# A change to a kernel

A Trainium2 kernel in raw Bass. Each change is traced through the code before it is run; then its result is given, and at the end why.

## The inputs

The reference program's inputs, by name, type and shape:

~~~text
x: float32 [8192, 128]
adj: float32 [8192, 8192]
L0_gnn_W: float32 [128, 128]
L0_ffn_gate_w: float32 [128, 8]
L0_ffn_gate_b: float32 [8]
L0_ffn_W1: float32 [8, 128, 256]
L0_ffn_b1: float32 [8, 256]
L0_ffn_W2: float32 [8, 256, 128]
L0_ffn_b2: float32 [8, 128]
L1_gnn_weight: float32 [256, 128]
L1_gnn_bias: float32 [128]
L1_ffn_Wg: float32 [128, 8]
L1_ffn_bg: float32 [8]
L1_ffn_W1: float32 [8, 128, 256]
L1_ffn_b1: float32 [8, 256]
L1_ffn_W2: float32 [8, 256, 128]
L1_ffn_b2: float32 [8, 128]
~~~

## The kernel

This version passes the check below. Parts that the changes do not touch are left out, as marked.

~~~python
from contextlib import ExitStack
import numpy as np
import concourse.bass as bass
from concourse import mybir
F32 = mybir.dt.float32
F32R = mybir.dt.float32r
ALU = mybir.AluOpType
ACT = mybir.ActivationFunctionType
AX = mybir.AxisListType
P = 128
N = 8192
D = 128
E = 8
H = 256
TOPK = 2
PW = 1024
NP = N // PW
JB = N // P
TT = PW // P
CH = 512
CT = CH // P
NC = PW // CH
RING = 4
WIDE = 2 * RING
WT = 2 * E * H // PW
UNITS = NC * E
LEAD = 3
LN_EPS = 1e-5
W_AT = 2 * RING
W_IN = (0, NP + 1)
ROW_TILES = NP * TT * 8
def schedule(kind, tiles=JB, lead=0):
    at = {}
    def put(pos, *what):
        at.setdefault(pos, []).append(what)
    def front(s, c, spread=(2, 4, 6, 9, 12, 15, 17, 20, 24)):
        put(s - 1, "own_sum", 1, c)
        for step, what in zip(spread, ("own_turn", "graph_out", "moments", "normalise", "turn", "gate",
                                       "softmax", "choose", "weights_turn")):
            put(s + step, what, 1, c)
    def units(s, spacing, back, c):
        for e in range(E):
            put(s + int(spacing * e), "unit", back, c, e)
            put(s + int(spacing * (e + 1)), "second", back, c, e)
    def next_y(s, p, c):
        for i in range(3):
            put(s + (2 if kind == "finish" else 4) * i, f"next{i + 1}", p, c)
    if kind in ("steady", "finish"):
        put(-1, "save", 2, 0)
        put(-1 if kind == "finish" else 2, "add", 2, 0)
    if kind == "second":
        front(0, 0)
        front(32, 1)
        units(31, 4, 1, 0)
    if kind == "steady":
        front(2, 0)
        units(-1, 4, 2, 1)
        put(32, "save", 2, 1)
        put(35, "add", 2, 1)
        if tiles < JB:
            next_y(38, (JB - tiles) // TT - 2, 0)
            next_y(50, (JB - tiles) // TT - 2, 1)
        front(35, 1)
        units(31, 4, 1, 0)
    if kind == "finish":
        front(0, 0, range(2, 20, 2))
        front(10, 1, range(2, 20, 2))
        units(-1, 1.5, 2, 1)
        units(19, 1.5, 1, 0)
        units(31, 1.5, 1, 1)
        for pos, back, c in ((11, 2, 1), (31, 1, 0), (43, 1, 1)):
            put(pos, "save", back, c)
            put(pos + (0 if back == 2 else 1), "add", back, c)
        if tiles:
            for pos, p, c in ((14, NP - 2, 0), (20, NP - 2, 1), (34, NP - 1, 0), (46, NP - 1, 1)):
                next_y(pos, p, c)
    if kind == "first":
        for k, stages in AFTER.items():
            for name, c in stages:
                put(k if k != CLOSE else 4 if name == "sum_cols" else -1, name, 0, c)
    for stages in at.values():
        stages.sort(key=lambda w: ORDER.index(w[0]) if w[0] in ORDER else len(ORDER))
    slots = [-1 - -(JB * (k + 1) // tiles) for k in range(tiles)]
    if not tiles:
        yield ("acc", 1, 0)
    for pos in range(-1, JB + lead):
        for k in range(tiles):
            if slots[k] == pos:
                yield ("tile", JB - tiles + k)
                if k == 0 and kind != "first":
                    yield ("acc", 1, 0)
        if pos < JB - 1:
            yield from at.get(pos - (lead if tiles else 0), ())
        elif pos == JB - 1:
            for late in range(pos - (lead if tiles else 0), JB):
                yield from at.get(late, ())
def ahead(tiles):
    return LEAD * JB // max(tiles, 1) if tiles else 0
ORDER = ("unit", "second", "save", "add")
CLOSE = RING - 1
AFTER = {CLOSE: (("sum_hi", 0), ("sum_lo", 0), ("sum_cols", 0), ("saved", 0)), 6: (("close", 0),),
         8: (("degrees_root", 0),), 9: (("degrees", 0), ("next1", 0)), 10: (("next_root", 0),), 15: (("next2", 0),),
         17: (("next_hi", 0),), 23: (("next3", 0), ("next1", 1)), 24: (("next_root", 1),), 31: (("next2", 1),),
         33: (("next_hi", 1),), 39: (("next3", 1), ("low_out", 0)), 43: (("low_out", 1),), 47: (("low_add", 0),),
         51: (("low_add", 1),)}
def by_pool(jb):
    return jb % 5 % 2 == 0
def row_pass(p):
    rows = [[("row", t, c) for c in range(p, NP)] for t in range(TT)]
    cols = [[("col", jb) for jb in range(t * p, (t + 1) * p)] for t in range(TT)]
    if p == 1:
        return sum(rows, []) + sum(cols, [])
    return sum((r + c for r, c in zip(rows, cols)), [])
def index(G, jb):
    if isinstance(G, int) and G < NP:
        return LOW + sum(JB - q * TT for q in range(G)) + jb - G * TT
    return G * JB + jb
LOW = sum(p * TT for p in range(NP))
class Steps:
    def __init__(self, eng, sem):
        self.eng, self.sem, self.done, self.shift = eng, sem, 0, None
    def loop(self, var, first, per, times):
        self.shift, self.start, self.per, self.times = (var - first) * per, self.done, per, times
    def end_loop(self):
        assert self.done == self.start + self.per, (self.done - self.start, self.per)
        self.done, self.shift = self.start + self.per * self.times, None
    def wait(self, ins):
        ins.then_inc(self.sem, 1)
        self.done += 1
        self.eng.wait_ge(self.sem, self.done if self.shift is None else self.shift + self.done)
def two_layers(nc, x, adj_rows, adj_cols, w_gnn0, w_gnn1_own, w_gnn1_agg, bias_gnn1, w_experts,
               b1, b2, w_gate, b_gate, ident_in, select_in, below_in, out):
    ctx = ExitStack()
    with ctx:
        def sb(name, shape, dt=F32):
            return ctx.enter_context(nc.sbuf_tensor(name, shape, dt))
        def sem(name):
            return ctx.enter_context(nc.semaphore(name))
        xs = sb("xs", [P, JB, D])
        y_hi = sb("y_hi", [P, JB, D], F32R)
        y_lo = sb("y_lo", [P, JB, D], F32R)
        raw = sb("raw", [P, RING, PW])
        a_hi = sb("a_hi", [P, RING, PW], F32R)
        a_lo = sb("a_lo", [P, RING, PW], F32R)
        with nc.sbuf_tensor("early", [P, WIDE - RING, PW], F32) as early:
            pass
        w_hi = sb("w_hi", [P, WT, PW], F32R)
        w_lo = sb("w_lo", [P, WT, PW], F32R)
        xn = sb("xn", [P, TT, D])
        xt_hi = sb("xt_hi", [P, NC, CH], F32R)
        xt_lo = sb("xt_lo", [P, NC, CH], F32R)
        act = sb("act", [P, 2, CH])
        g_hi = sb("g_hi", [P, 2, CH], F32R)
        g_lo = sb("g_lo", [P, 2, CH], F32R)
        acc_s = sb("acc_s", [P, NC, CH])
        cmp_gt = sb("cmp_gt", [P, CT, E, E])
        cmp_eq = sb("cmp_eq", [P, CT, E, E])
        turn = sb("turn", [P, CT, D])
        cw_t = sb("cw_t", [2 * E, NC, CH], F32R)
        wg0 = sb("wg0", [P, D])
        wg1_agg = sb("wg1_agg", [P, D])
        wg1_own_hi = sb("wg1_own_hi", [P, D], F32R)
        wg1_own_lo = sb("wg1_own_lo", [P, D], F32R)
        bias1 = sb("bias1", [P, D])
        ident = sb("ident", [P, P])
        gate = sb("gate", [P, 2 * E])
        gate_hi = sb("gate_hi", [P, 2 * E], F32R)
        gate_lo = sb("gate_lo", [P, 2 * E], F32R)
        gate_b = sb("gate_b", [P, 2 * E])
        eb1 = sb("eb1", [P, 2, 2 * E])
        eb2_hi = sb("eb2_hi", [2 * E, 2, D], F32R)
        eb2_lo = sb("eb2_lo", [2 * E, 2, D], F32R)
        ones = sb("ones", [P, 1], F32R)
        select = sb("select", [2 * E, E])
        select_r = sb("select_r", [2 * E, E], F32R)
# ... lines 176 to 196 left out
        acc = ctx.enter_context(nc.psum_tensor("acc", [P, NC, CH], F32))
        hid = ctx.enter_context(nc.psum_tensor("hid", [P, 2, CH], F32))
        cwb = ctx.enter_context(nc.psum_tensor("cwb", [P, CH], F32))
        yps = ctx.enter_context(nc.psum_tensor("yps", [P, CH], F32))
        mix = ctx.enter_context(nc.psum_tensor("mix", [P, NC, CH], F32))
# ... lines 202 to 217 left out
        a_used = sem("a_used")
        y_made = sem("y_made")
        y_hi_made = sem("y_hi_made")
        y_lo_made = sem("y_lo_made")
        acc_saved = sem("acc_saved")
        xn_made = sem("xn_made")
        xt_psum = sem("xt_psum")
# ... lines 225 to 235 left out
        cwb_psum = sem("cwb_psum")
        hid_psum = sem("hid_psum")
        gelu_made = sem("gelu_made")
        scaled = sem("scaled")
# ... lines 240 to 261 left out
        LATER = NP - 1
        def turns(G, layer, again, c):
            return G * NC + c if layer == 0 else NC * NP + (G - NP) * 2 * NC + 2 * c + again
        def tile_use(G, jb):
            before = ROW_TILES * RING // WIDE - LOW
            if not isinstance(G, int) or (G, jb) >= (W_IN[0], W_AT):
                before += WT
            if not isinstance(G, int) or (G, jb) >= (W_IN[1], W_AT):
                before += WT
            return (before + index(G, jb)) // RING if isinstance(G, int) \
                else G * (JB // RING) + (before + jb) // RING
        def panel(t, G, layer, n=TT, first=0):
            if isinstance(G, int):
                a = (G - layer * NP) * TT + first
                return t[:, a:a + n]
            return t[:, bass.ds((G - layer * NP) * TT + first, n)]
        passes = [row_pass(p) for p in range(NP)]
        summed = {}
# ... lines 280 to 290 left out
        def col_sums(p, c):
            return hid[:, c] if p % 2 == 0 else (cwb, yps)[c][:]
        def cw_bank(e, tail):
            return acc[:, 0] if tail and e % 2 else cwb[:]
        def pooled_by(p):
            return max(n for (q, _), n in pooled.items() if q <= p)
        def wait_freed(eng, p, item):
            what, *n = item
            if what == "col":
                eng.wait_ge(a_lo_made, index_low(p, n[0]) + 1)
                if by_pool(n[0]):
                    eng.wait_ge(col_added, pooled[p, n[0]])
            else:
                by_act, count = summed[(p, *n)]
                eng.wait_ge(row_sum_act if by_act else row_sum_dve, count)
        def wide(k):
            s = k % WIDE
            return raw[:, s] if s < RING else early[:, s - RING]
        def index_low(p, jb):
            return sum(q * TT for q in range(p)) + jb
# ... lines 311 to 323 left out
            def weight_tiles(layer):
                for i in range(WT):
                    sp.wait_ge(a_lo_made, index(W_IN[layer], W_AT + i) - RING + 1)
                    sp.dma_start(raw[:, i], w_experts[layer, i]).then_inc(landed[i], 16)
# ... lines 328 to 351 left out
            sp.wait_ge(stored, 16 * NP * NC)
        @block.tensor
        def _(pe):
            def three(o, l_hi, l_lo, r_hi, r_lo, start, stop):
                pe.matmul(o, l_hi, r_hi, start=start, stop=False)
                pe.matmul(o, l_hi, r_lo, start=False, stop=False)
                return pe.matmul(o, l_lo, r_hi, start=False, stop=stop)
            def product(jb, first, last):
                s = jb % RING
                for hi_or_lo, left in ((a_hi, y_hi), (a_lo, y_hi), (a_hi, y_lo)):
                    for c in range(NC):
                        mm = pe.matmul(acc[:, c], left[:, jb], hi_or_lo[:, s, c * CH:(c + 1) * CH],
                                       start=(first and hi_or_lo is a_hi and left is y_hi),
                                       stop=(last and left is y_lo))
                mm.then_inc(a_used, 1)
            def low_tile(p, jb):
                if jb == 0 and p > 1:
                    pe.wait_ge(acc_saved, p - 1)
                    pe.wait_ge(deg_made, p - 1)
                if jb % CT == 0:
                    pe.wait_ge(y_lo_made, jb // CT + 1)
                pe.wait_ge(a_lo_made, index_low(p, jb) + 1)
                for part in () if by_pool(jb) else (a_hi, a_lo):
                    for c in range(NC):
                        pe.matmul(col_sums(p, c), ones[:].broadcast_to([P, P]), part[:, jb % RING, c * CH:(c + 1) * CH],
                                  start=(jb == 1 and part is a_hi), stop=False)
                product(jb, jb == 0, jb == p * TT - 1)
            def sum_cols(p):
                pe.wait_ge(sum_lo_made, p)
                for part in (xt_hi, xt_lo):
                    for c in range(NC):
                        mm = pe.matmul(col_sums(p, c), ones[:].broadcast_to([P, P]), part[:, c],
                                       start=False, stop=(part is xt_lo))
                mm.then_inc(col_sums_psum, 1)
            def tile(G, layer, jb, first_panel):
                first = jb == (G * TT if layer == 0 else 0)
                if first:
                    pe.wait_ge(acc_saved, G + LATER)
                if first_panel and jb % CT == 0:
                    pe.wait_ge(y_lo_made, layer * NP * NC + jb // CT + 1)
                pe.wait_ge(a_lo_made, index(G, jb) + 1)
                product(jb, first, jb == JB - 1)
            def low_out(n, c):
                pe.wait_ge(acc_saved, n + 1)
                if n > 0:
                    pe.wait_ge(low_added, (n - 1) * NC + c + 1)
                for t in range(CT):
                    mm = pe.matmul(mix[:, c, t * P:(t + 1) * P], acc_s[:, c, t * P:(t + 1) * P], wg0[:],
                                   start=True, stop=True)
                mm.then_inc(graph_psum, 1)
            def bank_free(G, c):
                if isinstance(G, int) and G == 0:
                    pe.wait_ge(low_added, (LATER - 1) * NC + c + 1)
                else:
                    pe.wait_ge(out_added, (G - 1) * NC + c + 1)
            def turn_chunk(G, layer, again, c):
                if layer == 1 and not again:
                    bank_free(G, c)
                pe.wait_ge(xn_made, turns(G, layer, again, c) + 1)
                for t in range(CT):
                    mm = pe.transpose(mix[:, c, t * P:(t + 1) * P], xn[:, c * CT + t], ident[:])
                mm.then_inc(xt_psum, 1)
            def graph_out(G, layer, c):
                pe.wait_ge(acc_saved, G + 1 + LATER)
                if layer == 0:
                    bank_free(G, c)
                if layer == 1:
                    pe.wait_ge(xt_lo_made, turns(G, 1, 0, c) + 1)
                for t in range(CT):
                    o = mix[:, c, t * P:(t + 1) * P]
                    col = slice(t * P, (t + 1) * P)
                    if layer == 1:
                        pe.matmul(o, xt_hi[:, c, col], wg1_own_hi[:], start=True, stop=False)
                        pe.matmul(o, xt_hi[:, c, col], wg1_own_lo[:], start=False, stop=False)
                        pe.matmul(o, xt_lo[:, c, col], wg1_own_hi[:], start=False, stop=False)
                    mm = pe.matmul(o, acc_s[:, c, col], (wg1_agg if layer else wg0)[:],
                                   start=(layer == 0), stop=True)
                mm.then_inc(graph_psum, 1)
            def gates(G, layer, c):
                pe.wait_ge(xt_lo_made, turns(G, layer, layer, c) + 1)
                ge = slice(layer * E, (layer + 1) * E)
                for t in range(CT):
                    col = slice(t * P, (t + 1) * P)
                    mm = three(mix[:, c, t * E:(t + 1) * E], xt_hi[:, c, col], xt_lo[:, c, col],
                               gate_hi[:, ge], gate_lo[:, ge], True, True)
                mm.then_inc(gate_psum, 1)
            def weights_turn(G, c):
                pe.wait_ge(cw_made, G * NC + c + 1)
                for t in range(CT):
                    mm = pe.transpose(mix[0:2 * E, c, t * P:(t + 1) * P], cw_pair[:, t].bitcast(F32), ident[:])
                mm.then_inc(cwt_psum, 1)
            def unit(G, layer, c, e, tail):
                u = G * UNITS + c * E + e
                bank = cw_bank(e, tail)
                if e == 0:
                    pe.wait_ge(cwt_made, G * NC + c + 1)
                    if isinstance(G, int) and G == layer * NP and c == 0:
                        pe.wait_ge(w_lo_made, (layer + 1) * WT)
                if not (isinstance(G, int) and G == 0 and c + e == 0):
                    pe.wait_ge(scaled, u * 2 - (2 if tail else 0))
                pe.matmul(bank, select_r[:, e:e + 1].broadcast_to([2 * E, P]), cw_t[:, c],
                          start=True, stop=True).then_inc(cwb_psum, 1)
                for half in range(2):
                    if not (isinstance(G, int) and G == 0 and c + e == 0):
                        pe.wait_ge(gelu_made, (u - 1) * 2 + half + 1)
                    col = e * H + half * P
                    three(hid[:, half], w_hi[:, col // PW, col % PW:col % PW + P],
                          w_lo[:, col // PW, col % PW:col % PW + P], xt_hi[:, c], xt_lo[:, c],
                          True, True).then_inc(hid_psum, 1)
            def second(G, layer, c, e):
                if e == 0:
                    if not (isinstance(G, int) and G == 0 and c == 0):
                        pe.wait_ge(y_saved, G * NC + c)
                    pe.matmul(yps[:], eb2_hi[:, layer], cw_t[:, c], start=True, stop=False)
                    pe.matmul(yps[:], eb2_lo[:, layer], cw_t[:, c], start=False, stop=False)
                for half in range(2):
                    v = (G * UNITS + c * E + e) * 2 + half
                    col = (e * 2 + half) * D
                    l_hi = w_hi[:, WT // 2 + col // PW, col % PW:col % PW + D]
                    l_lo = w_lo[:, WT // 2 + col // PW, col % PW:col % PW + D]
                    pe.wait_ge(g_hi_made, v + 1)
                    pe.matmul(yps[:], l_hi, g_hi[:, half], start=False, stop=False)
                    pe.matmul(yps[:], l_lo, g_hi[:, half], start=False, stop=False)
                    pe.wait_ge(g_lo_made, v + 1)
                    pe.matmul(yps[:], l_hi, g_lo[:, half], start=False,
                              stop=(e == E - 1 and half == 1)).then_inc(y_done, 1)
            def add(G, c):
                pe.wait_ge(y_saved, G * NC + c + 1)
                for t in range(CT):
                    mm = pe.transpose(mix[:, c, t * P:(t + 1) * P], turn[:, t], ident[:])
                mm.then_inc(out_psum, 1)
            def run(G, kind, layer, e_layer, tiles=JB, first_panel=False):
                for what, *n in schedule(kind, tiles):
                    if what == "tile":
                        tile(G, layer, n[0], first_panel)
                        continue
                    back, c, *e = n
                    if what == "sum_cols":
                        sum_cols(NP - 1)
                    elif what == "low_out":
                        low_out(LATER - 1, c)
                    elif what == "own_turn" and e_layer == 1:
                        turn_chunk(G - back, 1, 0, c)
                    elif what == "graph_out":
                        graph_out(G - back, e_layer, c)
                    elif what == "turn":
                        turn_chunk(G - back, e_layer, e_layer, c)
                    elif what == "gate":
                        gates(G - back, e_layer, c)
                    elif what == "weights_turn":
                        weights_turn(G - back, c)
                    elif what == "unit":
                        unit(G - back, e_layer, c, *e, not tiles)
                    elif what == "second":
                        second(G - back, e_layer, c, *e)
                    elif what == "add":
                        add(G - back, c)
            pe.wait_ge(consts_lo, 1)
            for p in range(NP):
                for k, (what, *n) in enumerate(passes[p]):
                    if what == "col":
                        low_tile(p, n[0])
                    for stage, c in AFTER.get(k, ()) if p > 1 else ():
                        if stage == "sum_cols":
                            sum_cols(p - 1)
                        elif stage == "low_out":
                            low_out(p - 2, c)
            run(0, "first", 0, 0, first_panel=True)
            run(1, "second", 0, 0, JB - TT)
            for G in range(2, NP):
                run(G, "steady", 0, 0, JB - G * TT)
            run(NP, "finish", 1, 0, first_panel=True)
            run(NP + 1, "second", 1, 1)
            with pe.Fori(NP + 2, 2 * NP) as G:
                run(G, "steady", 1, 1)
            run(2 * NP, "finish", 1, 1, tiles=0)
        @block.scalar
        def _(sc):
            def copy(o, i):
                return nc.scalar.activation(o, i, ACT.Copy)
            sc.wait_ge(consts_in, 16 * len(consts))
            copy(select_r[:], select[:])
            for full, hi, _ in splits:
                ins = copy(hi[:], full[:])
            ins.then_inc(consts_hi, 1)
            def next_y(count, p, layer, half):
                sc.wait_ge(y_made, count + 1)
                if layer == 1:
                    sc.wait_ge(a_used, index(p - NP, (p - NP + 1) * TT - 1) + 1)
                copy(panel(y_hi, p, layer, CT, half * CT), turn[:]).then_inc(y_hi_made, 1)
            def save_low(n):
                sc.wait_ge(a_used, sum(q * TT for q in range(n + 2)))
                if n > 0:
                    sc.wait_ge(graph_psum, n * NC)
                copy(acc_s[:], acc[:]).then_inc(acc_saved, 1)
            def sum_hi(p):
                sc.wait_ge(col_added, pooled_by(p))
                copy(xt_hi[:].rearrange("p c n -> p (c n)"), added).then_inc(sum_hi_made, 1)
            def high(full, s, use, at, used):
                sc.wait_ge(landed[s], (use + 1) * 16)
                if used is not None:
                    sc.wait_ge(a_used, used)
                copy(a_hi[:, at], full).then_inc(a_hi_made, 1)
            for p in range(NP):
                for k, (what, *n) in enumerate(passes[p]):
                    s, use = k % WIDE, (p * JB + k) // WIDE
                    if what == "col":
                        i = index_low(p, n[0])
                        high(wide(k), s, use, i % RING, i - RING + 1 if i >= RING else None)
                    elif summed[(p, *n)][0]:
                        if n[0] == 0 and p > 1:
                            sc.wait_ge(deg_made, p - 1)
                        sc.wait_ge(landed[s], (use + 1) * 16)
                        nc.scalar.activation(wide(k), wide(k), ACT.Copy,
                                             accum_out=sums[:, p % 2, n[0], n[1]:n[1] + 1]).then_inc(row_sum_act, 1)
                    for stage, half in AFTER.get(k, ()):
                        if stage == "sum_hi" and p > 1:
                            sum_hi(p - 1)
                        elif stage == "saved" and p > 1:
                            save_low(p - 2)
                        elif stage == "next_hi" and p > 0:
                            next_y((p - 1) * NC + half, p - 1, 0, half)
            def weights(layer):
                for i in range(WT):
                    n = tile_use(W_IN[layer], W_AT) - 1
                    if layer == 0 and i == 0:
                        sc.wait_ge(a_lo_made, LOW)
                        sc.wait_ge(row_sum_dve, len(summed) // 2)
                        sc.wait_ge(col_added, len(pooled))
                    sc.wait_ge(landed[i], (n + 1) * 16)
                    copy(w_hi[:, i], raw[:, i]).then_inc(w_hi_made, 1)
            def tile(G, jb):
                if isinstance(G, int) and G in W_IN and jb == W_AT:
                    weights(W_IN.index(G))
                high(raw[:, jb % RING], jb % RING, tile_use(G, jb), jb % RING, index(G, jb) - RING + 1)
            def turned(G, layer, again, c):
                sc.wait_ge(xt_psum, turns(G, layer, again, c) + 1)
                copy(xt_hi[:, c], mix[:, c]).then_inc(xt_hi_made, 1)
            def unit(G, layer, c, e):
                start = isinstance(G, int) and G == 0 and c + e == 0
                for half in range(2):
                    v = (G * UNITS + c * E + e) * 2 + half
                    sc.wait_ge(hid_psum, v + 1)
                    if not start:
                        sc.wait_ge(g_lo_made, v - 1)
                    b = (layer, e * 2 + half)
                    nc.scalar.activation(act[:, half], hid[:, half], ACT.Gelu,
                                         bias=eb1[:, b[0], b[1]:b[1] + 1]).then_inc(gelu_made, 1)
                for half in range(2):
                    v = (G * UNITS + c * E + e) * 2 + half
                    sc.wait_ge(scaled, v + 1)
                    if not start:
                        sc.wait_ge(y_done, v - 1)
                    copy(g_hi[:, half], act[:, half]).then_inc(g_hi_made, 1)
            nexts = NP * NC
            def save(G, c, last):
                sc.wait_ge(y_done, (G * UNITS + (c + 1) * E) * 2)
                if last is not None:
                    sc.wait_ge(y_lo_made, last)
                if not (isinstance(G, int) and G == 0 and c == 0):
                    sc.wait_ge(out_psum, G * NC + c)
                copy(turn[:].rearrange("p t d -> p (t d)"), yps[:]).then_inc(y_saved, 1)
            def run(G, kind, layer, e_layer, tiles=JB):
                nonlocal nexts
                for what, *n in schedule(kind, tiles, ahead(tiles)):
                    if what == "tile":
                        tile(G, n[0])
                        continue
                    back, c, *e = n
                    if what == "acc":
                        sc.wait_ge(a_used, index(G - 1, JB - 1) + 1)
                        if isinstance(G, int) and G == 1:
                            sc.wait_ge(graph_psum, LATER * NC)
                        copy(acc_s[:], acc[:]).then_inc(acc_saved, 1)
                    elif what == "own_turn" and e_layer == 1:
                        turned(G - back, 1, 0, c)
                    elif what == "turn":
                        turned(G - back, e_layer, e_layer, c)
                    elif what == "gate" and e_layer == 0:
                        q = (G - back) * NC + c
                        sc.wait_ge(logits_made, q + 1)
                        nc.scalar.activation(pr[:], lg[:], ACT.Exp).then_inc(exp_made, 1)
                    elif what == "weights_turn":
                        q = (G - back) * NC + c
                        sc.wait_ge(cwt_psum, q + 1)
                        copy(cw_t[:, c], mix[0:2 * E, c]).then_inc(cwt_made, 1)
                    elif what == "unit":
                        unit(G - back, e_layer, c, *e)
                    elif what == "save":
                        save(G - back, c, nexts if e_layer == 0 else None)
                    elif what == "next2" and kind != "first":
                        next_y(nexts, NP + back, 1, c)
                        nexts += 1
                    elif what == "next_hi":
                        next_y((NP - 1) * NC + c, NP - 1, 0, c)
                    elif what == "sum_hi":
                        sum_hi(NP - 1)
                    elif what == "saved":
                        save_low(LATER - 1)
            run(0, "first", 0, 0)
            run(1, "second", 0, 0, JB - TT)
            for G in range(2, NP):
                run(G, "steady", 0, 0, JB - G * TT)
            run(NP, "finish", 1, 0)
            run(NP + 1, "second", 1, 1)
            with sc.Fori(NP + 2, 2 * NP) as G:
                run(G, "steady", 1, 1)
            run(2 * NP, "finish", 1, 1, tiles=0)
        @block.gpsimd
        def _(pool):
            def root(t, n, made, done, count):
                pool.wait_ge(made, count + 1)
                nc.gpsimd.tensor_tensor(t[:, 0:n], t[:, 0:n], minus_half[:, 0:n], ALU.pow).then_inc(done, 1)
            def after(stage, p, half):
                if stage == "degrees_root":
                    root(deg, TT, deg_made, deg_rooted, p)
                elif stage == "next_root":
                    root(n_rstd, CT, next_var, next_rstd, p * NC + half)
            def add_col(p, k, jb):
                if jb == 0:
                    if p > 1:
                        pool.wait_ge(sum_lo_made, p - 1)
                    nc.gpsimd.memset(added, 0.0).then_inc(col_cleared, 1)
                    pool.wait_ge(col_cleared, p)
                else:
                    pool.wait_ge(col_added, pooled[p, jb] - 1)
                pool.wait_ge(landed[k % WIDE], ((p * JB + k) // WIDE + 1) * 16)
                nc.gpsimd.tensor_tensor(added, added, wide(k), ALU.add).then_inc(col_added, 1)
            def rank_of(q):
                pool.wait_ge(compared, q + 1)
                eq = cmp_eq[:].rearrange("p t a b -> p t (a b)")
                nc.gpsimd.tensor_tensor(eq, eq, below[:].unsqueeze(1).broadcast_to([P, CT, E * E]),
                                        ALU.mult).then_inc(pool_step, 1)
                pool.wait_ge(pool_step, q + 1)
                nc.gpsimd.tensor_tensor(cmp_gt[:], cmp_gt[:], cmp_eq[:], ALU.add).then_inc(rank_made, 1)
            def unit(G, c, e):
                for half in range(2):
                    pool.wait_ge(g_hi_made, (G * UNITS + c * E + e) * 2 + half + 1)
                    nc.gpsimd.tensor_tensor(g_lo[:, half], act[:, half], g_hi[:, half].bitcast(F32),
                                            ALU.subtract).then_inc(g_lo_made, 1)
            def next_low(i):
                pool.wait_ge(y_hi_made, NP * NC + i + 1)
                y = slice(i * CT, (i + 1) * CT)
                nc.gpsimd.tensor_tensor(y_lo[:, y], turn[:], y_hi[:, y].bitcast(F32),
                                        ALU.subtract).then_inc(y_lo_made, 1)
            def run(G, kind, tiles=JB):
                for what, *n in schedule(kind, tiles, ahead(tiles)):
                    if what == "tile":
                        continue
                    back, c, *e = n
                    if what == "moments":
                        root(rstd, CT, token_var, token_rstd, (G - back) * NC + c)
                    elif what == "softmax":
                        rank_of((G - back) * NC + c)
                    elif what == "unit":
                        unit(G - back, c, *e)
                    elif what == "next3":
                        next_low(back * NC + c)
                    elif what == "next1":
                        root(n_rstd, CT, next_var, next_rstd, NP * NC + back * NC + c)
            nc.gpsimd.memset(minus_half[:], -0.5).then_inc(half_set, 1)
            pool.wait_ge(half_set, 1)
            for p in range(NP):
                for k, (what, *n) in enumerate(passes[p]):
                    if what == "col" and by_pool(n[0]):
                        add_col(p, k, n[0])
                    for stage, half in AFTER.get(k, ()) if p > 0 else ():
                        after(stage, p - 1, half)
            for k in sorted(AFTER):
                for stage, half in AFTER[k]:
                    after(stage, NP - 1, half)
            run(1, "second", JB - TT)
            for G in range(2, NP):
                run(G, "steady", JB - G * TT)
            run(NP, "finish")
            run(NP + 1, "second")
            with pool.Fori(NP + 2, 2 * NP) as G:
                run(G, "steady")
            run(2 * NP, "finish", tiles=0)
        @block.vector
        def _(ve):
            v = nc.vector
            steps = Steps(ve, dve_step)
            steps.wait(v.memset(ones[:].bitcast(F32), 1.0))
            ve.wait_ge(consts_hi, 1)
            for full, hi, lo in splits:
                ins = v.tensor_tensor(lo[:], full[:], hi[:].bitcast(F32), ALU.subtract)
            ins.then_inc(consts_lo, 1)
            ve.wait_ge(x_in, 16)
            def moments(p, layer, first, n, st, m, r, var_sem):
                v.memset(pad[:], 0.0)
                for t in range(n):
                    ins = v.bn_stats(st[:, t], panel(xs, p, layer, 1, first + t).rearrange("p o d -> p (o d)"))
                steps.wait(ins)
                v.memset(pad[:], 0.0)
                for t in range(n):
                    ins = v.bn_aggr(m[:, t], st[:, t])
                steps.wait(ins)
                v.tensor_scalar(r[:, 0:n], m[:, 0:n, 1], LN_EPS, None, ALU.add).then_inc(var_sem, 1)
            def next1(p, layer, half):
                moments(p, layer, half * CT, CT, n_stats, n_mv, n_rstd, next_var)
            def next2(count, p, layer, half, scale):
                ve.wait_ge(next_rstd, count + 1)
                if count > 0:
                    ve.wait_ge(y_lo_made, count)
                if scale:
                    steps.wait(v.tensor_tensor(n_rstd[:], n_rstd[:],
                                               (d_is[:, half * CT + p * TT:half * CT + p * TT + CT] if isinstance(p, int)
                                                else d_is[:, bass.ds(p * TT + half * CT, CT)]), ALU.mult))
                for t in range(CT):
                    ins = v.tensor_scalar(turn[:, t], panel(xs, p, layer, 1, half * CT + t).rearrange("p o d -> p (o d)"),
                                          n_mv[:, t, 0:1], n_rstd[:, t:t + 1], ALU.subtract, ALU.mult)
                ins.then_inc(y_made, 1)
            def next3(count, p, layer, half):
                ve.wait_ge(y_hi_made, count + 1)
                v.tensor_tensor(panel(y_lo, p, layer, CT, half * CT), turn[:],
                                panel(y_hi, p, layer, CT, half * CT).bitcast(F32),
                                ALU.subtract).then_inc(y_lo_made, 1)
            def degrees(p):
                ve.wait_ge(deg_rooted, p + 1)
                scale = d_is[:, p * TT:(p + 1) * TT] if isinstance(p, int) else d_is[:, bass.ds(p * TT, TT)]
                steps.wait(v.tensor_copy(scale, deg[:]))
            def low(full, at, i):
                ve.wait_ge(a_hi_made, i + 1)
                v.tensor_tensor(a_lo[:, at], full, a_hi[:, at].bitcast(F32),
                                ALU.subtract).then_inc(a_lo_made, 1)
            def close(p):
                for mine, done in ((True, row_sum_act), (False, row_sum_dve)):
                    ve.wait_ge(done, max(n for q, (by_act, n) in summed.items() if by_act == mine and q[0] <= p))
                if p > 0:
                    ve.wait_ge(col_sums_psum, p)
                    diag = act[:].rearrange("p c (t n) -> p (c t) n", n=P)
                    for c in range(NC):
                        ins = v.tensor_tensor(diag[:, c * CT:(c + 1) * CT],
                                              col_sums(p, c).rearrange("p (t n) -> p t n", n=P),
                                              ident[:].unsqueeze(1).broadcast_to([P, CT, P]), ALU.mult)
                    steps.wait(ins)
                    steps.wait(v.tensor_reduce(sums[:, p % 2, :, p - 1], diag, AX.X, ALU.add))
                v.tensor_reduce(deg[:], sums[:, p % 2, :, max(p - 1, 0):], AX.X, ALU.add).then_inc(deg_made, 1)
            def low_out(p, c):
                add_rows(p, c, (p - 1) * NC + c)
                ins = v.memset(pad[:], 0.0)
                ins.then_inc(low_added, 1)
            def add_rows(G, c, count):
                ve.wait_ge(graph_psum, count + 1)
                for t in range(CT):
                    xt = xs[:, G * TT + c * CT + t]
                    col = G * TT + c * CT + t
                    ins = v.scalar_tensor_tensor(xt, mix[:, c, t * P:(t + 1) * P], d_is[:, col:col + 1], xt,
                                                 ALU.mult, ALU.add)
                steps.wait(ins)
            def after(stage, p, half):
                if stage == "degrees":
                    degrees(p)
                elif stage == "next1":
                    next1(p, 0, half)
                elif stage == "next2":
                    next2(p * NC + half, p, 0, half, True)
                elif stage == "next3":
                    next3(p * NC + half, p, 0, half)
                elif stage == "sum_lo" and p > 0:
                    ve.wait_ge(sum_hi_made, p)
# ... lines 814 to 831 left out
            def weights(layer):
                for i in range(WT):
                    ve.wait_ge(w_hi_made, layer * WT + i + 1)
                    v.tensor_tensor(w_lo[:, i], raw[:, i], w_hi[:, i].bitcast(F32),
                                    ALU.subtract).then_inc(w_lo_made, 1)
            def tile(G, jb):
                if isinstance(G, int) and G in W_IN and jb == W_AT:
                    weights(W_IN.index(G))
                low(raw[:, jb % RING], jb % RING, index(G, jb))
            def turned(G, layer, again, c):
                ve.wait_ge(xt_hi_made, turns(G, layer, again, c) + 1)
                v.tensor_tensor(xt_lo[:, c], mix[:, c], xt_hi[:, c].bitcast(F32),
                                ALU.subtract).then_inc(xt_lo_made, 1)
            def own_sum(G, c):
                v.tensor_tensor(xn[:, c * CT:(c + 1) * CT], panel(y_hi, G, 1, CT, c * CT).bitcast(F32),
                                panel(y_lo, G, 1, CT, c * CT).bitcast(F32), ALU.add).then_inc(xn_made, 1)
            def graph_out(G, layer, c):
                if layer == 0:
                    add_rows(G, c, (LATER + G) * NC + c)
                    return
                ve.wait_ge(graph_psum, (LATER + G) * NC + c + 1)
                for t in range(CT):
                    m = mix[:, c, t * P:(t + 1) * P]
                    ins = v.tensor_tensor(m, m, bias1[:], ALU.add)
                steps.wait(ins)
                xt = panel(xs, G, 1, CT, c * CT).rearrange("p t d -> p (t d)")
                steps.wait(v.scalar_tensor_tensor(xt, mix[:, c], 0.0, xt, ALU.max, ALU.add))
            def normalise(G, layer, c):
                ve.wait_ge(token_rstd, G * NC + c + 1)
                for t in range(CT):
                    ins = v.tensor_scalar(xn[:, c * CT + t],
                                          panel(xs, G, layer, 1, c * CT + t).rearrange("p o d -> p (o d)"),
                                          mv[:, t, 0:1], rstd[:, t:t + 1], ALU.subtract, ALU.mult)
                ins.then_inc(xn_made, 1)
            def gates(G, layer, c):
                ve.wait_ge(gate_psum, G * NC + c + 1)
                bg = gate_b[:, layer * E:(layer + 1) * E].unsqueeze(1).broadcast_to([P, CT, E])
                steps.wait(v.tensor_tensor(lg[:], mix[:, c, 0:CT * E].rearrange("p (t e) -> p t e", e=E),
                                           bg, ALU.add))
                if layer == 0:
                    steps.wait(v.tensor_reduce(top[:], lg[:], AX.X, ALU.max))
                    v.tensor_tensor(lg[:], lg[:], top[:].unsqueeze(2).broadcast_to([P, CT, E]),
                                    ALU.subtract).then_inc(logits_made, 1)
            def softmax(G, c):
                ve.wait_ge(exp_made, G * NC + c + 1)
                steps.wait(v.tensor_reduce(top[:], pr[:], AX.X, ALU.add))
                steps.wait(v.reciprocal(inv[:], top[:]))
                steps.wait(v.tensor_tensor(pr[:], pr[:], inv[:].unsqueeze(2).broadcast_to([P, CT, E]),
                                           ALU.mult))
            def compare(score):
                other = score[:].unsqueeze(2).broadcast_to([P, CT, E, E])
                own = score[:].unsqueeze(3).broadcast_to([P, CT, E, E])
                steps.wait(v.tensor_tensor(cmp_gt[:], other, own, ALU.is_gt))
                v.tensor_tensor(cmp_eq[:], other, own, ALU.is_equal).then_inc(compared, 1)
            def choose(G, layer, c):
                ve.wait_ge(rank_made, G * NC + c + 1)
                steps.wait(v.tensor_reduce(rank[:], cmp_gt[:], AX.X, ALU.add))
                if layer == 0:
                    ins = v.scalar_tensor_tensor(cw[:], rank[:], TOPK - 0.5, pr[:], ALU.is_lt, ALU.mult)
                else:
                    ins = v.tensor_scalar(cw[:], rank[:], TOPK - 0.5, None, ALU.is_lt)
                steps.wait(ins)
                steps.wait(v.tensor_copy(cw_pair[:, :, 0:E], cw[:]))
                v.tensor_tensor(cw_pair[:, :, E:2 * E], cw[:], cw_pair[:, :, 0:E].bitcast(F32),
                                ALU.subtract).then_inc(cw_made, 1)
            def unit(G, c, e, tail):
                u = G * UNITS + c * E + e
                for half in range(2):
                    if half == 0:
                        ve.wait_ge(cwb_psum, u + 1)
                    ve.wait_ge(gelu_made, 2 * u + half + 1)
                    v.tensor_tensor(act[:, half], act[:, half], cw_bank(e, tail), ALU.mult).then_inc(scaled, 1)
            def add(G, layer, c):
                ve.wait_ge(out_psum, G * NC + c + 1)
                xt = panel(xs, G, layer, CT, c * CT).rearrange("p t d -> p (t d)")
                v.tensor_tensor(xt, xt, mix[:, c], ALU.add).then_inc(out_added, 1)
            def run(G, kind, layer, e_layer, tiles=JB):
                for what, *n in schedule(kind, tiles, ahead(tiles)):
                    if what == "tile":
                        tile(G, n[0])
# ... lines 912 to 935 left out
                    elif what == "add":
                        add(G - back, e_layer, c)
                    elif kind == "first":
                        after(what, NP - 1, c)
                    elif what == "next1":
                        ve.wait_ge(out_added, back * NC + c + 1)
                        next1(NP + back, 1, c)
                    elif what == "next2":
                        next2((NP + back) * NC + c, NP + back, 1, c, False)
            def loop(first, layer):
                with ve.Fori(first, first + NP - 2) as G:
                    steps.loop(G, first, STEPS, NP - 2)
                    run(G, "steady", layer, layer)
                    steps.end_loop()
            run(0, "first", 0, 0)
            run(1, "second", 0, 0, JB - TT)
            for G in range(2, NP):
                run(G, "steady", 0, 0, JB - G * TT)
            run(NP, "finish", 1, 0)
            run(NP + 1, "second", 1, 1)
            loop(NP + 2, 1)
            run(2 * NP, "finish", 1, 1, tiles=0)
STEPS = 18
def program(nc, shapes):
    args = [nc.dram_tensor("in_" + name, shape, F32, kind="ExternalInput").ap() for name, shape in shapes]
    out = nc.dram_tensor("out", (P, JB, D), F32, kind="ExternalOutput").ap()
    two_layers(nc, *args, out)
# ... lines 963 to 966 left out
    def lay(a):
        return np.ascontiguousarray(a)
# ... lines 969 to 1002 left out
~~~

## The check

Each version is built for the chip and then run in the instruction-level simulator with its race detector on. The run must end, and the outputs must be finite and agree with the reference within bounds. A version can fail by a data race, a semaphore race, a deadlock, NaN or inf, wrong values, a read of memory that it has not written, or a refusal by the build. The simulator fills memory that was never written with NaN and refuses most reads of bytes that still belong to an earlier tile.

## Change 1, to the kernel above

~~~diff
--- before.py
+++ after.py
@@ -43,10 +43,12 @@
             put(s + int(spacing * e), "unit", back, c, e)
             put(s + int(spacing * (e + 1)), "second", back, c, e)
     def next_y(s, p, c):
-        for i in range(3):
-            put(s + (2 if kind == "finish" else 4) * i, f"next{i + 1}", p, c)
+        for step, what in zip((0, 1, 3, 5, 7) if kind == "finish" else (0, 2, 4, 7, 9),
+                              ("next1", "next_root", "next2", "next_hi", "next3")):
+            put(s + step, what, p, c)
+    if kind in ("second", "steady"):
+        put(JB - 1, "save", 1, 0)
     if kind in ("steady", "finish"):
-        put(-1, "save", 2, 0)
         put(-1 if kind == "finish" else 2, "add", 2, 0)
     if kind == "second":
         front(0, 0)
@@ -72,7 +74,7 @@
             put(pos, "save", back, c)
             put(pos + (0 if back == 2 else 1), "add", back, c)
         if tiles:
-            for pos, p, c in ((14, NP - 2, 0), (20, NP - 2, 1), (34, NP - 1, 0), (46, NP - 1, 1)):
+            for pos, p, c in ((14, NP - 2, 0), (22, NP - 2, 1), (34, NP - 1, 0), (46, NP - 1, 1)):
                 next_y(pos, p, c)
     if kind == "first":
         for k, stages in AFTER.items():
@@ -639,7 +641,7 @@
                         unit(G - back, e_layer, c, *e)
                     elif what == "save":
                         save(G - back, c, nexts if e_layer == 0 else None)
-                    elif what == "next2" and kind != "first":
+                    elif what == "next_hi" and kind != "first":
                         next_y(nexts, NP + back, 1, c)
                         nexts += 1
                     elif what == "next_hi":
@@ -707,7 +709,7 @@
                         unit(G - back, c, *e)
                     elif what == "next3":
                         next_low(back * NC + c)
-                    elif what == "next1":
+                    elif what == "next_root":
                         root(n_rstd, CT, next_var, next_rstd, NP * NC + back * NC + c)
             nc.gpsimd.memset(minus_half[:], -0.5).then_inc(half_set, 1)
             pool.wait_ge(half_set, 1)
~~~

### Trace

1. Hunks.
- `next_y`: three placements become five, `next1`, `next_root`, `next2`, `next_hi`, `next3`, at offsets 0,2,4,7,9 (finish 0,1,3,5,7). Touches `turn`, `n_rstd`, `y_hi`, `y_lo`, semaphores `next_var`, `next_rstd`, `y_made`, `y_hi_made`, `y_lo_made`.
- `save` of (2, 0) at -1 becomes `save` of (1, 0) at JB-1 in "second" and "steady". Touches `turn`, bank `yps`, `y_saved`.
- finish: second `next_y` starts at 22, not 20.
- scalar: `next_y` is triggered by `next_hi` instead of `next2`.
- pool: `root(n_rstd…)` is triggered by `next_root` instead of `next1`.

2. Is position JB-1 = 63 emitted at all? On PE lead is 0: `for late in range(pos - (lead if tiles else 0), JB)` gives late = 63. On scalar with G=7, tiles=8, lead=24, late runs 39..63. Both yield `at[63]` once. `put(s + int(spacing * (e + 1)), "second"…)` with s=31 puts second e=7 at 63, and the sort by `ORDER` puts `save` after it. Emitted once, in the right place.

3. Is every chunk-0 panel still saved exactly once, in count order? Before, steady G saved G-2 at its start; now run G saves G-1 at its end. Run 1 saves 0; runs 2..7 save 1..6; finish 8 lost its -1 save of panel 6, which run 7 now does. Finish 8 keeps (6,1) at 11, (7,0) at 31, (7,1) at 43. Run 9 saves (8,0), loop runs 10..15 save 9..14, and finish 16 does (14,1), (15,0), (15,1). In a steady trip, (G-2,1) at 32 precedes (G-1,0) at 63, so `y_saved` counts stay consecutive: after run 1 it is 1, and in run 2 it is 2, then 3. PE's `add` waits `y_saved, G * NC + c + 1`, which still names the same save.

4. Can the earlier save deadlock scalar? It waits `y_done, (G * UNITS + (c + 1) * E) * 2`. For run 2, G-back = 1, this is (16+8)*2 = 48, met by PE's second e=7 at PE position 63. That comes after PE's last tile of the same run and before the next run's first tile, which waits `acc_saved`. Scalar emits tile 63 before the late items, and its unit e=7 at 59 precedes the save; vector's and pool's unit 59 likewise. The second therefore needs nothing that scalar emits after the save. `out_psum, G * NC + c` is 2 for panel 1: the add of (0,1) sits at PE position 35 of the same run. Its save at 32 is earlier on scalar. No cycle.

5. Can the save overwrite `turn` while a next step still reads it? In steady G=2, `next_hi` sits at 45 and 57, so `nexts` goes 16 → 18 before 63, and `sc.wait_ge(y_lo_made, last)` waits for 18, which pool's `next_low` supplies at 47 and 59 after reading `turn`. In run 1 the wait is 16, the last layer-0 `next3`. In run 9, `e_layer` is 1 and `last` is None. There the final `next_low` of finish 8 must be ordered otherwise: PE `tile` in run 8 waits `y_lo_made, layer * NP * NC + jb // CT + 1`, 32 at jb=60, and the y_done awaited by save(8,0) is incremented by later PE work. Covered by that line.

6. Does vector's `next2` write `turn` over an unread save? Steady: next2 at 42 and 54. Vector's own `add` for (G-2,1) at 35 waited `out_psum`, so PE's transpose of `turn` is complete; the next save is at 63. Finish: next2 at 17 and 25 follow the add at 11, and precede the save at 31. Next2 at 37 follows the add at 32 and precedes the save at 43; next2 at 49 follows the add at 44. The scalar saves in finish see `nexts` with next_hi 19, 27 before 31, and 39 before 43. The second next2 of each pair waits `y_lo_made, count`. Ordered.

7. Are the new triggers matched on each engine? Scalar tests `what == "next_hi" and kind != "first"` first; in kind "first" it falls to the following `next_hi` branch, as before. Layer-0 passes use `AFTER` directly on scalar, so `next_y((p - 1) * NC + half…)` is untouched. Pool calls its `run` only from G=1 on, so `next_root` there is always layer 1. Printed PE branches ignore all five names. Vector's printed branches take `next1` and `next2`; part of its chain (lines 912 to 935) is left out, and nothing printed shows it taking `next_root` or `next_hi`.

8. Does the delayed root break the handshake? Steady c=0: vector next1 at 38 raises `next_var`, pool root at 40 waits it and raises `next_rstd`, vector next2 at 42 waits it, scalar at 45 waits `y_made`, pool at 47 waits `y_hi_made`. c=1 is 50, 52, 54, 57, 59. Pool at 52 has both `next_root` and `softmax`; the former was inserted first. Its need is vector's 50, while rank needs vector's 52: consistent. At 59, pool does unit e=7 first, whose g_hi comes from scalar's 59, after next_hi 57. Finish: 14,15,17,19,21 then 22,23,25,27,29; pool's 14 softmax precedes 15 root and 16 moments. Every wait looks backwards in the common order.

9. Is `n_rstd` or `n_mv` overwritten early? The c=1 next1 comes at 50 after next2 at 42; in finish at 22 after 17, and 46 after 37. Pool's in-place power was already awaited by that next2, so its access is over.

10. Do late finish next steps starve PE? Index 14 (panel 7, c=0) is needed at jb=56, and ends at pool position 41 plus lead 3. Index 15 is needed at jb=60 and ends at 53 plus 3 = 56. Scalar's tile 56 needs only PE tile 52, whose input index 13 ends at 29 plus 3. No circular wait. The PE add for (7,1) sits at 44, well before.

11. Are PSUM banks safe? `yps` read by the new save: the next writer is second (2,1,0) at position 3 (or 0 in finish), which waits `y_saved, G * NC + c`. `mix[:, 0]` is rewritten by add at 2 (or -1 in finish), waiting `y_saved`; could the `weights_turn` result still be being read? Scalar copies it at 26 in steady (24 in second), earlier in its FIFO than the save at 63. The Trainium skill's PSUM page says two engines in one bank and quadrant collide, and that a semaphore on the producing instruction is the guard. The `y_saved` increment comes from the later ScalarE copy, and the Trainium skill calls that engine's queue strict FIFO; the `cwt_made` wait in PE's unit e=0 closes completion of the copy as well, since the seconds behind y_done follow it.

12. Do counts in the dynamic loop change? `STEPS` counts vector steps; `save` adds none there, and layer-1 loop runs have tiles=JB, so no `next_y`. The scalar loop's `save(G - 1, 0, None)` uses symbolic thresholds with the same form and one chunk-0 save per trip.

13. Weighing: no fault was found. The riskiest new access is the earlier ScalarE write of `turn` at position 63, closed by `sc.wait_ge(y_lo_made, last)` in layer 0 and by the `y_lo_made` wait in PE's `tile` before run 9. Remaining doubt lies in the left-out vector lines. The forecast is a pass.

Verdict before the run: it passes the check (chance of passing: 88 in 100).

### Result

The version failed with a data race.

~~~text
PsumBankConflict: PSUM bank conflict (core 0): PE WRITE(acc) and the earlier Activation READ(acc) both use PSUM bank 0, partitions 0-31, and nothing orders them: the earlier instruction is Activation instruction #2289 and engine PE is only synchronized with Activation instructions through #2288.
Prior Instruction I-17891 : ACT Activation wait:S[a_used]>=1024 out=[dt.float32@acc_s_set:[[1024, 128], [1, 1024]]] in=[dt.float32@acc_set:[[1024, 128], [1, 1024]], 0, 1, 0] func=ActivationFunctionType.Copy  update:S[acc_saved]++1
Current Instruction I-12317 :  PE Matmult wait:S[scaled]>=464 out=[dt.float32@acc_set:[[1024, 128], [1, 512]]] in=[dt.float32r@cw_t_set+512:[[1024, 16], [1, 512]], dt.float32r@select_r_set+1:[[8, 16], [0, 128]]] start_tensor_calc=True stop_tensor_calc=True tile_size=(32, 128) tile_position=(0, 0)  update:S[cwb_psum]++1
~~~

## Trying a fix

PE writes `acc` bank 0 while Activation's last `copy(acc_s[:], acc[:])` may still read it. The copy waits `a_used` 1024, so it belongs to run 16, `tiles=0`. PE's wait `scaled` 464 equals u*2-2 with u = 233: G 14, c 1, e 1, the first `cw_bank` use of `acc[:, 0]`, at position 0. Before, save (14, 0) followed the copy on Activation, and PE's `add` at -1 waited for its `y_saved`. The new `put(JB - 1, "save", 1, 0)` moves that save into run 15, ahead of the copy. With no tile, PE never waits for `acc_saved` before that write. A repair must order this copy before it: 7 low saves plus 16 run copies give 23, `G + LATER`. Waiting at PE's `acc` item covers every odd unit and keeps the earlier save.

~~~diff
--- before.py
+++ after.py
@@ -489,5 +489,7 @@
                         continue
                     back, c, *e = n
-                    if what == "sum_cols":
+                    if what == "acc" and not tiles:
+                        pe.wait_ge(acc_saved, G + LATER)
+                    elif what == "sum_cols":
                         sum_cols(NP - 1)
                     elif what == "low_out":
~~~

`acc_saved` reaches 23 only when the reported copy completes, so every later PE write to `acc[:, 0]` follows it. Activation reaches that copy after save (14, 0), which needs only PE work of run 15, so no cycle arises. Runs with tiles already wait in `tile`. The `cwb` bank is freed through the run-15 seconds. The remaining risk is another ordering in run 16 that the old save supplied, perhaps touching a left-out line; a pass is the likelier result. Chance of passing: 88 in 100.

The patched version passed the check.

The run confirms that ordering the last `acc` copy before the tail units removes the reported conflict, and that no second fault shows under the check; the patched version was not run on a chip. The patch cures the fault and keeps the moved saves. It orders slightly more than needed: unit (14, 1, 0) at position -1 uses `cwb`, yet now waits too, giving up its possible overlap with the copy.

## Why change 1 failed

The deciding rule is the message's, and the Trainium skill's PSUM page agrees: accesses by two engines to one bank and quadrant need a semaphore, whatever each does there. Before the change these lines were protected only as a side effect, by a `y_saved` wait meant for `turn`. A chip would be exposed too: an overlap raises `PSUM_COLLISION`, and `acc_s` may be wrong (not run).

The trace in hindsight. Step 11 went wrong: "Are PSUM banks safe?" examined only `yps` and `mix`, as though the moved save mattered only for the banks near it. Step 3 noted that the save at -1 had moved, but did not ask what else that save had ordered through `y_saved`.

Three printed places show it: `return acc[:, 0] if tail and e % 2 else cwb[:]`, the `("acc", 1, 0)` yielded ahead of position -1 when there are no tiles, and `units(-1, 1.5, 2, 1)`, which puts e=1 at position 0. In the failing version's tail, PE's first wait on `acc_saved` for this copy is in `graph_out` at position 4 (15+1+7 = 23), after the write. Step 13 therefore ranked the write of `turn` as riskiest and missed the reuse of `acc`. The counts of saves in step 3 hold on recount.

To carry over. When a change moves an instruction earlier on an in-order engine, list every instruction it used to follow there, and check whether another engine's wait on its semaphore was the only order on those, especially where a PSUM bank changes use in a tail run.
